# A change to a kernel

A Trainium2 kernel in raw Bass. Each change is traced through the code before it is run; then its result is given, and at the end why.

## The inputs

From the reference program:

~~~python
kernel_name = 'mk_adaln_d1_jaxref_r8_897bd7'
~~~

The reference program's inputs, by name, type and shape:

~~~text
L0_attn_x: float32 [8, 1024, 128]
L0_attn_Wq: float32 [512, 128]
L0_attn_Wk: float32 [512, 128]
L0_attn_Wv: float32 [1024, 128]
L0_attn_Wg: float32 [1024, 128]
L0_attn_Wo: float32 [128, 1024]
L0_attn_gn_weight: float32 [1024]
L0_attn_gn_bias: float32 [1024]
L0_ffn_W_r: float32 [128, 128]
L0_ffn_W_k: float32 [128, 128]
L0_ffn_W_v: float32 [128, 128]
L0_ffn_mu_r: float32 [128]
L0_ffn_mu_k: float32 [128]
L0_c: float32 [8, 128]
L0_wmod: float32 [128, 768]
~~~

## The kernel

This version passes the check below. Parts that the changes do not touch are left out, as marked.

~~~python
from contextlib import ExitStack
import numpy as np
import concourse.bass as bass
from concourse import mybir
F32 = mybir.dt.float32
F32R = mybir.dt.float32r
ALU = mybir.AluOpType
ACT = mybir.ActivationFunctionType
AXIS = mybir.AxisListType
P = 128
B, T, C = 8, 1024, 128
H, D, V = 8, 64, 128
PAIRS = H // 2
HALF = P // 2
QUARTER = D // 4
GC = 4
NCHUNK = B * T // P
NGROUP = NCHUNK // GC
CB = T // P
GB = CB // GC
W = GC * P
EPS = 1e-5
MID = T // 2
EARLY = 5
NX, NHT, NQ, NN, NY, NS = 7, 4, 2, 2 * GC, 4, 3
RING = 5
HOLD = {'mod_cols': 3, 'mod_gates': 3, 'nT0': 0, 'nT1': -1, 'q': 3, 'k': 1, 'v': 0, 'kT': 1, 'S': 2, 'gate': 0, 'n': 2, 'r': 2, 'ffn_k': 2, 'ffn': 1}
LAST, PARTS = NGROUP - 1, 2
# ... lines 29 to 35 stand in the diff
    "ffn_out", "ffn_psum", "gate", "gate_psum", "gate_clips", "gate_rows", "gates0", "gates1", "gates_psum", "gates_stored",
    "gn_mu", "gn_rstd", "gn_scale", "gn_var", "h2T", "h2T_edge", "hT_hi", "hT_lo", "h_full", "kT", "k_act",
    "k_odd0", "k_odd1", "k_psum", "last_apply", "last_delta", "last_ffn_out", "last_ffn_psum", "last_h2T",
    "last_heads", "last_k_act", "last_k_psum", "last_mix_k", "last_mix_r", "last_mv", "last_n1T", "last_neg",
    "last_out", "last_product", "last_r_psum", "last_r_tanh", "last_relu", "last_residual", "last_rstd",
    "last_scaled", "last_shift", "last_stats", "last_var", "last_y", "ln_apply0", "ln_apply1", "ln_mv0",
# ... lines 42 to 48 stand in the diff
    "w_mod", "w_qk", "w_qk_hi", "w_qk_lo", "w_v", "w_v_centred", "w_v_hi", "w_partners_hi", "w_partners_lo", "w_v_lo", "wffn_v",
    "wo_gated", "x0", "x1", "x2", "x3", "x4", "x5", "x6", "y", "zero_column",
)
PARTNERS = [(n + QUARTER) % (2 * QUARTER) for n in range(2 * QUARTER)]
def constants():
    inv_freq = (np.float32(1.0) / np.float32(10000.0) ** (np.arange(0, D, 2, dtype=np.float32) / np.float32(D)))
    angle = (np.arange(T, dtype=np.float32)[:, None] * inv_freq.astype(np.float32)[None, :]).astype(np.float32)
    cos, sin = np.cos(angle), np.sin(angle)
    tables = np.stack([np.concatenate([cos, cos], 1), np.concatenate([-sin, sin], 1)])
    tables = tables.reshape(2, T, 2, 2, QUARTER).transpose(0, 1, 3, 2, 4).reshape(2, T, D)
    cosines, sines = (table.reshape(T, 2, 2, QUARTER)[:, :, 1, :] for table in tables)
    rotary_q = np.concatenate([tables, tables], 2).transpose(2, 0, 1)
    rotary_q[:, 1, :] = rotary_q[:, 1, :].reshape(-1, len(PARTNERS), T)[:, PARTNERS, :].reshape(P, T)
    rotary_q = rotary_q.reshape(P, 2 * T)
    gamma = 1.0 - np.exp2(-5.0 - np.arange(H, dtype=np.float64))
# ... lines 64 to 72 left out
def build(nc, x, xT, cT, w_mod, w_qkT, w_gT, w_vT, w_oT, norm_wb, w_ffnT, ffn_mu, const, const_q, out):
    with ExitStack() as ctx:
        def sb(name, shape, dt=F32):
            return ctx.enter_context(nc.sbuf_tensor(name, shape, dt))
# ... lines 77 to 87 left out
        ident = const_part(P)
# ... lines 89 to 102 left out
        silu_c = sb("silu_c", [P, B])
        gates = sb("gates", [P, 2, 2 * C])
        gate_rows = sb("gate_rows", [B, 2 * C])
        gate_pos = sb("gate_pos", [B, 2 * C])
        mod_cols = sb("mod_cols", [P, 4, B])
        minus_half = sb("minus_half", [P, 1])
        eps = sb("eps", [P, 1])
        warm = sb("warm", [P, 1])
        v_mean = sb("v_mean", [P, H])
        ln_stats = sb("ln_stats", [P, 2, GC, 6])
        ln_mv = sb("ln_mv", [P, 2, GC, 2])
        ln_var = sb("ln_var", [P, 2, GC])
        ln_neg = sb("ln_neg", [P, 2, GC])
        ln_rows = sb("ln_rows", [P, 2, 2, GC])
# ... lines 117 to 122 stand in the diff
        rot_k = sb("rot_k", [P, 2, H, D])
        sin_k = sb("sin_k", [P, H, D])
        k_odd = sb("k_odd", [P, 2, PAIRS, D])
        kT = sb("kT", [P, PAIRS, P])
        turned = sb("turned", [P, W])
        swapped = sb("swapped", [P, W])
        qT = sb("qT", [P, NQ, PAIRS, W])
        S = sb("S", [P, NS, PAIRS, V])
        v = sb("v", [P, 2, 2, PAIRS, V])
        A = sb("A", [P, 2, PAIRS, HALF])
        gn_sum = sb("gn_sum", [P, 2, 2, PAIRS])
        gn_var = sb("gn_var", [P, 2, 2, PAIRS])
        gn_rstd = sb("gn_rstd", [P, 2, 2, PAIRS])
        N = sb("N", [P, NN, 2, PAIRS, V])
# ... lines 137 to 144 left out
        r_tanh = by(GC, mix_r[:, :])
# ... lines 146 to 154 left out
        written_rows = nc.dram_tensor("written_rows", (2, 2, W), F32, kind="Internal").ap()
# ... lines 156 to 158 left out
        sem = {}
# ... lines 160 to 164 left out
            def wait_ge(self, name, value):
                if value > self.at.get(name, 0):
                    self.at[name] = value
                    self.e.wait_ge(sem[name], value)
        bank_of = {}
# ... lines 170 to 173 left out
        def heads_of(i):
            return (by(PAIRS, out_bank[:, :]), by(PAIRS, bank_of["heads", i])) if i in SPARE else [o[:, :, :] for o in O]
        def banks_before(i):
            return max((j + 1 for j in range(i) if (j in SPARE) == (i in SPARE)), default=0)
        def due(t, every, many, first=0):
            return (t // every,) if t % every == 0 and first <= t // every < many else ()
# ... lines 180 to 183 left out
        def from_halves(pair, which, n):
            return pair[:, :, which * W // 2:(which + 1) * W // 2].rearrange("p h (n t) -> p h n t", n=n)
        def in_halves(blocks):
            return blocks.rearrange("p n (h t) -> p h n t", h=2)
        def states(i, half):
            return (2 * CB - 1) * (i // CB) + 2 * (i % CB) + half
        def swapped_keys(i):
            return "k_odd%d" % (i % 2), 32 * (i // 2 + 1)
        def stored(g):
            return "out%d" % (g % NX), 16 * (g // NX + (PARTS if g == LAST else 1))
        def gated(n):
            return ("y", n + 1) if n < LAST * H else ("last_y", n - LAST * H + 1)
        def chunks_of(part):
            return slice(part * PJ, (part + 1) * PJ)
        def tokens_of(part, shift=0):
            return slice(part * PW + shift, (part + 1) * PW + shift)
        def outs(g):
# ... lines 201 to 207 stand in the diff
            return ("tables%d" % c, 16) if c < EARLY_TABLES else ("late_tables", 16 * (CB - EARLY_TABLES))
        def loaded(g):
            return "x%d" % (g % NX), 16 * (g // NX + 1)
        def with_partners(w):
            return w.rearrange("c (a n q) -> c a n q", n=2, q=QUARTER)
        steps = range(-62, NCHUNK + 5)
        block = ctx.enter_context(nc.Block())
        @block.tensor
        def _(e):
            at = Passed(e)
            def take_bank(what, *free, adjoining=1):
                ready = [n for n in range(RING + 1 - adjoining) if not held & set(range(n, n + adjoining))]
                first = min(ready, key=lambda n: sorted(taken[n:n + adjoining], reverse=True))
                for n in range(first, first + adjoining):
                    for name, value in released.get(n, ()):
                        at.wait_ge(name, value)
                    released[n] = free
                    taken[n] = max(takes) + HOLD.get(what[0], 0)
                    takes.append(max(takes) + 1)
                bank_of[what] = ring[:, first:first + adjoining, :] if adjoining > 1 else ring[:, first, :]
                return bank_of[what]
            def hold_heads(i):
# ... lines 230 to 234 left out
                bank_of["heads", i] = ring[:, n, :]
# ... lines 236 to 240 left out
            def take_two(what, *free):
                pair = take_bank(what, *free, adjoining=2)
# ... lines 243 to 251 left out
            def transpose_halves(pair, at_column, tokens):
                for half, bank in enumerate(pair):
                    rows = halves(half)
                    done = e.transpose(bank[:, at_column:at_column + HALF], tokens[rows, :], ident[rows, rows])
                return done
            def mod_columns():
                bank = take_bank("mod_cols", ("mod_cols", 1))
# ... lines 259 to 263 left out
            def mod_gates():
                bank = bank_of["mod_gates"] = out_bank
# ... lines 266 to 269 left out
            def project_q_pair(p):
                cols = slice(p * P, (p + 1) * P)
                bank = take_bank(("q", p), ("cos_q", p + 1))
# ... lines 273 to 278 left out
                bank = bank_of["q_partners", p] = O[p % 2][:, :, :].rearrange("p n v -> p (n v)")
                split_matmul(bank, [mix_k[s][:, cols] for s in ("hi", "lo")], h_parts(0)).then_inc(sem["proj_q"])
            def warm_up(n):
                zeros = h2T[:, 0, 1:1 + P]
                at.wait_ge("zero_column", 1)
                for _ in range(n):
                    matmul(out_bank[:, 0:P], zeros, zeros, True, True)
            def keep_busy(bank, n, wide):
                data = wqk["hi"][:, 0:W] if wide else ident
                for _ in range(n):
                    matmul(bank[:, 0:W if wide else P], data[:, 0:P], data, True, True)
            def transpose_n(g, which):
                free = ("h_full", g + 1), ("h2T", g + 1)
                bank = take_bank((f"nT{which}", g), free[which])
                at.wait_ge("const", 16)
                for j in range(GC):
# ... lines 295 to 300 stand in the diff
                bank = take_bank(("q", m), ("cos_q", m + 1))
                at.wait_ge("w_qk_lo", 1)
                at.wait_ge("hT_hi", g + 1)
                at.wait_ge("hT_lo", g + 1)
                split_matmul(bank[:, :], [wqk[s][:, cols] for s in ("hi", "lo")], h_parts(g)).then_inc(sem["proj_q"])
            def project_k(i):
                g, j = divmod(i, GC)
                bank = take_bank(("k", i), ("sin_k", i + 1))
                at.wait_ge("w_qk_lo", 1)
                at.wait_ge("hT_hi", g + 1)
                at.wait_ge("hT_lo", g + 1)
                split_matmul(bank[:, :], h_parts(g, slice(j * P, (j + 1) * P)), [wqk[s][:, H * D:2 * H * D] for s in ("hi", "lo")]
                             ).then_inc(sem["proj_k"])
            def project_v(i, odd):
                g, j = divmod(i, GC)
                cols = slice(odd * W, (odd + 1) * W)
                bank = take_bank(("v", odd, i), ("v_" + "EO"[odd], i + 1))
# ... lines 318 to 322 left out
            def transpose_k(i):
                pair = take_two(("kT", i), ("A_E", i + 1), ("A_O", i + 1))
                at.wait_ge("rot_k", i + 1)
                flat = rot_k[:, i % 2, :, :].rearrange("p h d -> p (h d)")
# ... lines 327 to 329 left out
            def state(i):
                new = [take_bank(("S", half, i), ("S", states(i, half) + 1)) for half in range(1 if last(i) else 2)]
                at.wait_ge("rot_k", i + 1)
# ... lines 333 to 335 left out
                for n in range(PAIRS):
                    for half, bank in enumerate(new):
                        for odd in range(2):
                            rows = halves(half ^ odd)
                            keys = k_odd[rows, i % 2, n, :] if odd else rot_k[rows, i % 2, 2 * n, :]
                            done = matmul(bank[halves(odd), n * V:(n + 1) * V], keys, v[rows, i % 2, odd, n, :], True, True)
                done.then_inc(sem["state"])
            def queries(i, odd, n, half):
                g, j = divmod(i, GC)
                return qT[halves(odd), g % NQ, n, j * P + half * HALF:j * P + (half + 1) * HALF]
            def scores(i):
                at.wait_ge("qT", PAIRS * (i // GC + 1))
                at.wait_ge("kT", i + 1)
                for n in range(PAIRS):
                    for half in range(2):
                        for odd in range(2):
                            bank = bank_of["kT", i][halves(half ^ odd), odd, W // 2 + n * HALF:W // 2 + (n + 1) * HALF]
                            done = matmul(bank, kT[halves(odd), n, halves(half)], queries(i, odd, n, half), True, True)
                done.then_inc(sem["scores"])
            def attend(i):
# ... lines 356 to 365 left out
                for n in range(PAIRS):
                    for half in range(2):
                        for odd in range(2):
                            rows = halves(half ^ odd)
                            done = matmul(heads[odd][halves(half), n, :], A[rows, odd, n, :], v[rows, i % 2, odd, n, :],
# ... lines 371 to 383 left out
            def project_gate(n):
                g, h = divmod(n, H)
                cols = slice(h * V, (h + 1) * V)
                bank = take_bank(("gate", n), ("gate", n + 1))
                at.wait_ge("w_g_lo", 1)
                split_matmul(bank[:, :], [wg[s][:, cols] for s in ("hi", "lo")], h_parts(g)).then_inc(sem["gate_psum"])
            def turn_heads(m):
                g, n = divmod(m, PAIRS)
                pair = take_two(("n", m), ("last_scaled", 2 * PARTS) if m == NCHUNK - 1 else ("scaled", 2 * m + 2))
# ... lines 393 to 397 left out
            def project_out(n):
                g, h = divmod(n, H)
                if h == 0:
                    at.wait_ge("n_E", max(SPARE) + 1)
                    at.wait_ge("residual", g)
# ... lines 403 to 417 left out
            def last_transpose(part):
                bank = take_bank(("last_nT", part), ("last_h2T", part + 1))
                for j in range(PJ):
                    at.wait_ge("last_apply", PJ * part + j + 1)
                    done = e.transpose(bank[:, j * P:(j + 1) * P], normed[:, PJ * part + j, :], ident)
                done.then_inc(sem["last_n1T"])
            def last_r(part):
                bank = take_bank(("last_r", part), ("last_r_tanh", part + 1))
# ... lines 426 to 430 left out
            def last_k(part):
                bank = take_bank(("last_k", part), ("last_relu", part + 1))
                at.wait_ge("last_mix_k", part + 1)
                matmul(bank[:, 0:PW], wffn[:, 1, :], last_mixed["k"][:, tokens_of(part)], True, True).then_inc(sem["last_k_psum"])
            def last_ffn(part):
                bank = take_bank(("last_ffn", part), ("last_product", part + 1))
# ... lines 437 to 442 left out
            def project_r(g):
                bank = take_bank(("r", g), ("r_tanh", g + 1))
# ... lines 445 to 448 left out
                done.then_inc(sem["r_psum"])
            def project_ffn_k(g):
                bank = take_bank(("ffn_k", g), ("relu", g + 1))
# ... lines 452 to 455 left out
            def project_ffn_out(g):
                bank = take_bank(("ffn", g), ("product", g + 1))
# ... lines 458 to 478 left out
            scores(0)
# ... lines 480 to 486 left out
            scores(1)
# ... lines 488 to 496 left out
            scores(2)
# ... lines 498 to 506 left out
            scores(3)
# ... lines 508 to 517 left out
            scores(4)
# ... lines 519 to 526 left out
            for step in steps:
# ... lines 528 to 537 left out
                for i in due(step, 1, NCHUNK, 5):
                    scores(i)
# ... lines 540 to 545 left out
                for g in due(step - 13, GC, LAST - 1):
                    project_ffn_out(g)
                for m in due(step + 4, 1, NCHUNK, 9):
                    project_q(m)
                for i in due(step + 1, 1, NCHUNK, 6):
                    project_v(i, 1)
                for i in due(step - 4, 1, NCHUNK, 1):
                    project_gate(2 * i)
                for i in due(step + 1, 1, NCHUNK, 6):
                    project_v(i, 0)
                for g in due(step - 10, GC, LAST):
                    transpose_n(g, 1)
                for i in due(step - 4, 1, NCHUNK, 1):
                    project_gate(2 * i + 1)
                for i in due(step + 2, 1, NCHUNK, 7):
# ... lines 561 to 566 stand in the diff
            project_out(2 * (NCHUNK - 2) + 1)
            project_ffn_k(LAST - 1)
            last_out(0)
            last_out(1)
            project_r(LAST - 1)
            project_ffn_out(LAST - 1)
            at.wait_ge("n_O", NCHUNK)
            keep_busy(O[1][:, :, :].rearrange("p n v -> p (n v)"), 5, True)
            last_transpose(0)
            keep_busy(O[1][:, :, :].rearrange("p n v -> p (n v)"), 4, True)
            last_transpose(1)
            last_k(0)
            last_r(0)
            last_k(1)
            last_ffn(0)
# ... lines 582 to 584 left out
        def _(e):
            at = Passed(e)
            def split_w(name, raw_w, parts):
                e.activation(parts["hi"][:, :], raw_w, ACT.Copy).then_inc(sem[name + "_hi"])
            def scale_v_mean():
                at.wait_ge("v_sum", 1)
                e.activation(v_mean[:, :], v_mean[:, :], ACT.Copy, scale=1.0 / V).then_inc(sem["v_mean"])
            def round_w_v(odd):
                cols = slice(odd * W, (odd + 1) * W)
                at.wait_ge("w_v_centred", 1 if odd else 2)
                e.activation(wv["hi"][:, cols], raw_vc[:, cols], ACT.Copy).then_inc(sem["w_v_hi"])
            def split_w_g():
                at.wait_ge("w_g", 16)
                split_w("w_g", raw_g, wg)
            def scale_norm():
                at.wait_ge("gn_mu", 32)
                e.activation(gn[:, 0, :], gn[:, 0, :], ACT.Copy, scale=float(np.sqrt(V))).then_inc(sem["gn_scale"])
            def norm_apply(g, which):
                at.wait_ge(f"ln_shift{which}", g + 1)
                at.wait_ge("n0T", min(g + NORM_AHEAD, BY_ROWS) if which else g)
                at.wait_ge("n1T", g if which else g - NORM_AHEAD + 1)
# ... lines 606 to 620 stand in the diff
                e.activation(hT["hi"][:, g % NHT, :], h_full[:, :], ACT.Copy).then_inc(sem["hT_hi"])
            def copy_v(i, odd):
                eo = "EO"[odd]
                at.wait_ge("proj_v_" + eo, i + 1)
                at.wait_ge("o", i - 1)
                at.wait_ge("state", i - 1)
                if odd:
                    for half in range(2):
                        done = e.activation(v[halves(half), i % 2, 1, :, :], by(PAIRS, bank_of["v", odd, i][halves(1 - half), :]), ACT.Copy)
                    done.then_inc(sem["v_O"])
                else:
                    e.activation(v[:, i % 2, 0, :, :], by(PAIRS, bank_of["v", odd, i][:, :]), ACT.Copy).then_inc(sem["v_E"])
            def copy_kT(i):
                at.wait_ge("T_k", i + 1)
                at.wait_ge("scores", i)
                e.activation(in_halves(kT[:, :, :]), from_halves(bank_of["kT", i], 0, PAIRS), ACT.Copy).then_inc(sem["kT"])
# ... lines 637 to 651 left out
            def gate_silu(n):
                at.wait_ge("gate_psum", n + 1)
                at.wait_ge(*gated(n - 2))
                e.activation(gate[:, n % 2, :], bank_of["gate", n][:, :], ACT.Silu).then_inc(sem["gate"])
            def scale_head(n):
# ... lines 657 to 660 left out
                e.activation(in_halves(by(GC, y[:, n % NY, :])), from_halves(bank_of["n", n // 2], n % 2, GC), ACT.Identity, bias=gn[:, 1, h:h + 1],
                             scale=gn[:, 0, h:h + 1]).then_inc(sem["scaled"])
            def modulate2(g):
# ... lines 664 to 668 left out
                e.activation(h2T[:, half, 1:1 + W], bank_of["nT1", g], ACT.Identity, bias=mod_cols[:, 2, b:b + 1],
                             scale=mod_cols[:, 3, b:b + 1]).then_inc(sem["h2T"])
                if half:
                    at.wait_ge("h2T", g)
                    e.activation(h2T[:, half, 0:1], h2T[:, half - 1, W:W + 1], ACT.Copy).then_inc(sem["h2T_edge"])
            def act_r(g):
                at.wait_ge("r_psum", g + 1)
                e.activation(r_tanh, by(GC, bank_of["r", g][:, :]), ACT.Tanh, scale=0.5).then_inc(sem["r_tanh"])
            def round_w_k():
                at.wait_ge("w_ffn", 32)
                e.activation(wk["hi"][:, :], wffn[:, 1, :], ACT.Copy).then_inc(sem["w_k_hi"])
            def round_w_partners():
                at.wait_ge("w_qk", 16)
                e.activation(with_partners(mix_k["hi"][:, :]), with_partners(raw_qk[:, 0:H * D])[:, :, ::-1, :], ACT.Copy
                             ).then_inc(sem["w_partners_hi"])
            def round_mix(g):
                at.wait_ge("proj_q", PAIRS)
                at.wait_ge("mix_k", g + 1)
                at.wait_ge("k_psum", g)
                e.activation(mix_k["hi"][:, :], delta[:, :], ACT.Copy).then_inc(sem["mix_k_hi"])
            def act_k(g):
                at.wait_ge("k_psum", g + 1)
                e.activation(k_act[:, :], bank_of["ffn_k", g][:, :], ACT.Relu).then_inc(sem["relu"])
                at.wait_ge("relu", g + 1)
# ... lines 693 to 696 left out
            def last_apply(part):
                at.wait_ge("last_shift", part + 1)
                at.wait_ge("n0T", BY_ROWS)
                at.wait_ge("n1T", LAST)
                for j in range(GC)[chunks_of(part)]:
                    e.activation(normed[:, j, :], X[:, LAST % NX, j, :], ACT.Identity, bias=ln_shift[:, 1, j:j + 1],
                                 scale=ln_rstd[:, 1, j:j + 1]).then_inc(sem["last_apply"])
            def last_scale(part):
                these = chunks_of(part)
                for n in LAST_HEADS:
# ... lines 707 to 709 left out
                    turned_head = from_halves(bank_of["n", NCHUNK - 1], n % 2, GC)
                    e.activation(in_halves(by(GC, y[:, n % NY, :])[:, these, :]), turned_head[:, :, these, :], ACT.Identity,
                                 bias=gn[:, 1, h:h + 1], scale=gn[:, 0, h:h + 1]).then_inc(sem["last_scaled"])
            def last_edge():
                at.wait_ge("mix_k", LAST - 1)
                at.wait_ge("h2T", LAST)
                e.activation(h2T[:, 1, 0:1], h2T[:, 0, W:W + 1], ACT.Copy).then_inc(sem["h2T_edge"])
            def last_modulate(part):
                at.wait_ge("last_n1T", part + 1)
                e.activation(h2T[:, 1, tokens_of(part, 1)], bank_of["last_nT", part][:, 0:PW], ACT.Identity,
                             bias=mod_cols[:, 2, B - 1:B], scale=mod_cols[:, 3, B - 1:B]).then_inc(sem["last_h2T"])
            def last_relu(part):
                at.wait_ge("last_k_psum", part + 1)
                e.activation(last_mixed["k"][:, tokens_of(part)], bank_of["last_k", part][:, 0:PW], ACT.Relu).then_inc(sem["last_relu"])
            def last_act_r(part):
                at.wait_ge("last_r_psum", part + 1)
                e.activation(last_tanh[:, chunks_of(part), :], by(PJ, bank_of["last_r", part][:, 0:PW]), ACT.Tanh, scale=0.5
# ... lines 727 to 738 left out
            norm_apply(0, 0)
# ... lines 740 to 749 left out
            norm_apply(1, 0)
# ... lines 751 to 765 left out
            norm_apply(2, 0)
# ... lines 767 to 781 left out
            for step in steps:
# ... lines 783 to 785 left out
                    square(i, 1)
                for g in due(step - 12, GC, LAST - 1):
                    act_r(g)
                for i in due(step + 2, 1, NCHUNK, 6):
                    copy_v(i, 1)
                for i in due(step - 3, 1, NCHUNK, 1):
                    gate_silu(2 * i)
                for i in due(step + 2, 1, NCHUNK, 6):
                    copy_v(i, 0)
                for g in due(step - 9, GC, LAST):
                    modulate2(g)
                for i in due(step - 3, 1, NCHUNK, 1):
                    gate_silu(2 * i + 1)
                for g in due(step + 6, GC, NGROUP, 3):
# ... lines 800 to 811 stand in the diff
                    scale_head(2 * i)
                for i in due(step - 3, 1, NCHUNK - 1, 1):
                    scale_head(2 * i + 1)
                for g in due(step - 9, GC, LAST):
                    round_mix(g)
            last_scale(0)
            last_scale(1)
            act_k(LAST - 1)
            act_r(LAST - 1)
            last_edge()
            last_apply(0)
            last_modulate(0)
            last_apply(1)
            last_modulate(1)
# ... lines 826 to 829 left out
        def _(e):
# ... lines 831 to 839 left out
            def mod_columns():
                bank = bank_of["mod_cols"]
                at.wait_ge("mod_cols_psum", 1)
                for n in range(4):
                    done = e.tensor_scalar(mod_cols[:, n, :], bank[:, n * B:(n + 1) * B], float(n % 2), None, ALU.add)
                done.then_inc(sem["mod_cols"])
            def mod_gates():
                raw = bank_of["mod_gates"][0:B, 0:2 * C]
                rows = gate_rows[:, :]
                at.wait_ge("gates_psum", 1)
                e.tensor_scalar(gate_pos[:, :], raw, 0.25, None, ALU.max).then_inc(sem["gate_clips"])
                e.tensor_scalar(rows, raw, -0.25, None, ALU.min).then_inc(sem["gate_clips"])
                at.wait_ge("gate_clips", 1)
                e.scalar_tensor_tensor(out=gate_pos[:, :], in0=raw, scalar=0.0, in1=gate_pos[:, :], op0=ALU.is_ge,
                                       op1=ALU.mult)
                at.wait_ge("gate_clips", 2)
                e.scalar_tensor_tensor(out=rows, in0=raw, scalar=0.0, in1=rows, op0=ALU.is_lt,
                                       op1=ALU.mult).then_inc(sem["gate_clips"])
                at.wait_ge("gate_clips", 3)
                e.tensor_tensor(rows, gate_pos[:, :], rows, ALU.add).then_inc(sem["gate_rows"])
            def ffn_weights(b):
                at.wait_ge(*gates_of(b))
                at.wait_ge("w_ffn", 32)
                at.wait_ge("ffn_psum", GB * (b - 1))
                e.scalar_tensor_tensor(out=wffn_v[:, b % 2, :], in0=wffn[:, 2, :], scalar=0.5, in1=gates[:, b % 2, C:2 * C],
                                       op0=ALU.mult, op1=ALU.mult).then_inc(sem["wffn_v"])
            def norm_stats(g, which):
                if which == 0:
                    at.wait_ge(*loaded(g))
                else:
                    at.wait_ge("residual", g + 1)
                at.wait_ge(*normed_by(g, which))
                at.wait_ge(f"ln_shift{which}", g)
                for j in range(GC):
                    e.bn_stats(ln_stats[:, which, j, :], X[:, g % NX, j, :]).then_inc(sem[f"ln_stats{which}"])
                for j in range(GC):
                    at.wait_ge(f"ln_stats{which}", GC * g + j + 1)
                    done = e.bn_aggr(ln_mv[:, which, j, :], ln_stats[:, which, j, :])
                done.then_inc(sem[f"ln_mv{which}"])
            def full_h(g):
                b = g // GB
                at.wait_ge("n0T", g + 1)
                if g == 0:
                    at.wait_ge("mod_cols", 1)
                at.wait_ge("hT_lo", g)
                e.tensor_scalar(h_full[:, :], bank_of["nT0", g], mod_cols[:, 1, b:b + 1], mod_cols[:, 0, b:b + 1],
                                ALU.mult, ALU.add).then_inc(sem["h_full"])
            def apply_rows(g):
                b = g // GB
                at.wait_ge("rows_read", 32 * (g - BY_ROWS + 1))
                at.wait_ge("hT_lo", g)
                e.scalar_tensor_tensor(out=h_full[:, :], in0=x_turned[:, :], scalar=mod_cols[:, 1, b:b + 1], in1=row_of[:, 0, :],
                                       op0=ALU.mult, op1=ALU.mult).then_inc(sem["rows_applied"])
# ... lines 893 to 896 left out
            def rotate_q_pair(p):
                at.wait_ge("const_q0", 16)
                at.wait_ge("proj_q", p + 1)
                at.wait_ge("qT", p - 1)
                e.tensor_tensor((turned, swapped)[p % 2][:, :], bank_of["q_partners", p], rotary_q[:, 1, 0:W], ALU.mult
                                ).then_inc(sem["sin_q"])
                e.tensor_tensor(qT[:, 0, p, :], bank_of["q", p][:, :], rotary_q[:, 0, 0:W], ALU.mult).then_inc(sem["cos_q"])
            def rotate_q(m):
                g, p = divmod(m, PAIRS)
                tokens = slice((g % GB) * W, (g % GB + 1) * W)
                bank = bank_of["q", m]
                at.wait_ge("const_q%d" % (g % GB), 16)
                at.wait_ge("proj_q", m + 1)
                at.wait_ge("qT", PAIRS)
# ... lines 911 to 913 left out
                e.tensor_tensor(qT[:, g % NQ, p, :], bank[:, :], rotary_q[:, 0, tokens], ALU.mult).then_inc(sem["cos_q"])
                at.wait_ge("sin_q", m + 1)
                at.wait_ge("qT", m)
                e.stream_shuffle(swapped[:, :], turned[:, :], PARTNERS).then_inc(sem["swapped"])
            def rotate_k(i):
                c, bank = i % CB, bank_of["k", i]
# ... lines 920 to 929 left out
                e.tensor_tensor(in_quarters(rot_k[:, i % 2, :, :]), k, cos.broadcast_to([P, 2 * H, 2, QUARTER]), ALU.mult
                                ).then_inc(sem["cos_k"])
                at.wait_ge("rot_k", i)
                e.tensor_tensor(in_quarters(sin_k[:, :, :]), k[:, :, ::-1, :], sin.broadcast_to([P, 2 * H, 2, QUARTER]),
                                ALU.mult).then_inc(sem["sin_k"])
            def mask(i, odd):
                eo = "EO"[odd]
                at.wait_ge("scores", i + 1)
                at.wait_ge("attend", i)
                e.tensor_tensor(A[:, odd, :, :], by(PAIRS, bank_of["kT", i][:, odd, W // 2:W]),
                                causal.unsqueeze(1).broadcast_to([P, PAIRS, HALF]), ALU.mult).then_inc(sem["A_" + eo])
            def add_state(i):
                for half in range(1 if last(i) else 2):
                    k = states(i, half)
                    new, old = S[:, k % NS, :, :], S[:, (k - 1) % NS, :, :]
                    added = by(PAIRS, bank_of["S", half, i][:, :])
# ... lines 946 to 963 left out
            def residual(g):
                xg = X[:, g % NX, :, :]
                at.wait_ge("out_head", H * (g + 1))
                e.tensor_tensor(xg, xg, by(GC, out_bank[:, :]), ALU.add).then_inc(sem["residual"])
# ... lines 968 to 986 left out
            def ffn_product(g):
                at.wait_ge("ffn_psum", g + 1)
                at.wait_ge("r_tanh", g + 1)
                e.scalar_tensor_tensor(out=product, in0=r_tanh, scalar=1.0, in1=by(GC, bank_of["ffn", g][:, :]),
                                       op0=ALU.add, op1=ALU.mult).then_inc(sem["product"])
            def last_gate(n):
                at.wait_ge("gate", n + 1)
                at.wait_ge("scaled", n + 1)
# ... lines 995 to 1020 left out
            def last_mix(part):
# ... lines 1022 to 1024 left out
                at.wait_ge("hT_hi", NGROUP)
                at.wait_ge("hT_lo", NGROUP)
                at.wait_ge("swapped", NCHUNK - PAIRS)
                at.wait_ge("qT", NCHUNK)
# ... lines 1029 to 1037 left out
            def last_product(part):
# ... lines 1039 to 1042 left out
                e.scalar_tensor_tensor(out=last_products[:, these, :], in0=last_tanh[:, these, :], scalar=1.0,
                                       in1=by(PJ, bank_of["last_ffn", part][:, 0:PW]), op0=ALU.add,
# ... lines 1045 to 1050 left out
            full_h(0)
# ... lines 1052 to 1065 left out
            full_h(1)
# ... lines 1067 to 1087 left out
            full_h(2)
# ... lines 1089 to 1100 left out
            for step in steps:
# ... lines 1102 to 1105 left out
                for g in due(step + 10, GC, NGROUP, 4):
# ... lines 1107 to 1117 left out
                for i in due(step, 1, NCHUNK, 5):
                    mask(i, 0)
                for i in due(step - 1, 1, NCHUNK, 5):
                    sum_squares(i, 0)
                for i in due(step - 1, 1, NCHUNK, 5):
                    sum_squares(i, 1)
                for i in due(step, 1, NCHUNK, 5):
                    add_state(i)
                for i in due(step - 5, 1, NCHUNK - 2, NCHUNK - GC):
                    last_gate(2 * i)
                for i in due(step - 5, 1, NCHUNK - 1, NCHUNK - GC):
                    last_gate(2 * i + 1)
                for g in due(step - 13, GC, LAST - 1):
                    ffn_product(g)
                for m in due(step + 4, 1, NCHUNK, 9):
# ... lines 1133 to 1138 stand in the diff
                    norm_heads(i, 1)
                for i in due(step + 2, 1, NCHUNK, 7):
                    rotate_k(i)
                for g in due(step - 8, GC, LAST):
                    residual(g)
            last_heads(0)
            last_heads(1)
            last_residual(0)
            last_stats(0)
            last_residual(1)
            last_stats(1)
            ffn_product(LAST - 1)
            last_mix(0)
            last_mix(1)
# ... lines 1153 to 1157 left out
        def _(e):
            at = Passed(e)
            def norm_rstd(g, which):
                at.wait_ge(f"ln_mv{which}", g + 1)
                at.wait_ge(*normed_by(g, which))
                e.tensor_tensor(ln_var[:, which, :], ln_mv[:, which, :, 1], eps[:, :].broadcast_to([P, GC]), ALU.add
                                ).then_inc(sem[f"ln_var{which}"])
                e.tensor_scalar(ln_neg[:, which, :], ln_mv[:, which, :, 0], -1.0, None, ALU.mult)
                at.wait_ge(f"ln_var{which}", g + 1)
                e.tensor_tensor(ln_rstd[:, which, :], ln_var[:, which, :], minus_half[:, :].broadcast_to([P, GC]), ALU.pow
                                ).then_inc(sem[f"ln_rstd{which}"])
                at.wait_ge(f"ln_rstd{which}", g + 1)
                e.tensor_tensor(ln_shift[:, which, :], ln_neg[:, which, :], ln_rstd[:, which, :], ALU.mult
                                ).then_inc(sem[f"ln_shift{which}"])
# ... lines 1172 to 1177 left out
                                with_partners(mix_k["hi"][:, :]).bitcast(F32), ALU.subtract).then_inc(sem["w_partners_lo"])
            def centre_w_v(odd):
                at.wait_ge("hT_lo", 1)
                cols, heads = slice(odd * W, (odd + 1) * W), slice(odd * PAIRS, (odd + 1) * PAIRS)
                at.wait_ge("v_mean", 1)
                e.tensor_tensor(by(PAIRS, raw_vc[:, cols]), by(PAIRS, raw_v[:, cols]),
                                v_mean[:, heads].unsqueeze(2).broadcast_to([P, PAIRS, V]), ALU.subtract).then_inc(sem["w_v_centred"])
            def split_w_g():
                at.wait_ge("w_g_hi", 1)
                e.tensor_tensor(wg["lo"][:, :], raw_g, wg["hi"][:, :].bitcast(F32), ALU.subtract).then_inc(sem["w_g_lo"])
            def low_h(g):
                at.wait_ge("h_full", g + 1)
                at.wait_ge("hT_hi", g + 1)
                e.tensor_tensor(hT["lo"][:, g % NHT, :], h_full[:, :], hT["hi"][:, g % NHT, :].bitcast(F32), ALU.subtract
# ... lines 1192 to 1198 stand in the diff
                at.wait_ge(*gates_of(b))
                at.wait_ge("w_ffn", 32)
                at.wait_ge("out_head", H * (GB * b - 1) + (half + 1) * PAIRS)
                e.tensor_tensor(wo_gated[:, these, :], wo[:, these, :],
                                gates[:, b % 2, 0:C].unsqueeze(1).broadcast_to([P, PAIRS, C]), ALU.mult).then_inc(sem["wo_gated"])
            def rotate_q(m):
                g, p = divmod(m, PAIRS)
                q = qT[:, g % NQ, p, :]
                if g == 0:
                    at.wait_ge("cos_q", m + 1)
                    at.wait_ge("sin_q", m + 1)
                    e.tensor_tensor(q, q, (turned, swapped)[m % 2][:, :], ALU.subtract).then_inc(sem["qT"])
                else:
                    at.wait_ge("swapped", m - PAIRS + 1)
                    e.tensor_tensor(q, q, swapped[:, :], ALU.add).then_inc(sem["qT"])
            def rotate_k(i):
                turned, sin = (a.rearrange("p h (k n d) -> p n (h k) d", k=2, n=2) for a in (rot_k[:, i % 2, :, :], sin_k[:, :, :]))
# ... lines 1216 to 1218 left out
                done.then_inc(sem["rot_k"])
# ... lines 1220 to 1229 left out
            def gate_head(n):
                at.wait_ge("gate", n + 1)
                at.wait_ge("scaled", n + 1)
# ... lines 1233 to 1299 left out
            for step in steps:
                for g in due(step + 7, GC, NGROUP, 3):
                    low_h(g)
                for g in due(step + 8, GC, NGROUP, BY_ROWS):
# ... lines 1304 to 1320 left out
                for g in due(step + 13, GC, NGROUP, 4):
# ... lines 1322 to 1332 left out
        def _(e):
            at = Passed(e)
            def load_x(g):
                if g >= NX:
                    at.wait_ge(*stored(g - NX))
                e.dma_start(X[:, g % NX, :, :], x_rows[g]).then_inc(sem["x%d" % (g % NX)], 16)
            def store(g):
                at.wait_ge("ffn_out", g + 1)
                e.dma_start(out_rows[g], X[:, g % NX, :, :]).then_inc(sem["out%d" % (g % NX)], 16)
            def swap_k(i):
                at.wait_ge("rot_k", i + 1)
                at.wait_ge("state", i - 1)
                for half in range(2):
                    odd_heads = rot_k[halves(1 - half), i % 2, :, :].rearrange("p (n e) d -> p n e d", e=2)[:, :, 1, :]
                    e.dma_start(k_odd[halves(half), i % 2, :, :], odd_heads).then_inc(sem["k_odd%d" % (i % 2)], 16)
# ... lines 1348 to 1353 stand in the diff
                e.dma_start(row_of[:, :, :], written_rows[g % 2].unsqueeze(0).broadcast_to([P, 2, W])).then_inc(sem["rows_read"], 16)
            def load_tables(c):
                columns = const[:, n_const + c * H * D:n_const + (c + 1) * H * D]
                e.dma_start(key_tables[:, c, :, :, :].rearrange("p k h d -> p (k h d)"), columns).then_inc(sem[tables(c)[0]], 16)
            def load_rotary(g):
                tokens = slice(g * W, (g + 1) * W)
                e.dma_start(rotary_q[:, :, tokens], const_q.rearrange("p (k t) -> p k t", k=2)[:, :, tokens]).then_inc(sem["const_q%d" % g], 16)
            def store_gates():
                at.wait_ge("gate_rows", 1)
                e.dma_start(stored_rows, gate_rows[:, :]).then_inc(sem["gates_stored"], 16)
            def load_gates(b):
                at.wait_ge("gates_stored", 16)
                at.wait_ge("wo_gated", 2 * (b - 1))
                at.wait_ge("wffn_v", b - 1)
                e.dma_start(gates[:, b % 2, :], stored_rows[b:b + 1, :].broadcast_to([P, 2 * C])).then_inc(sem["gates%d" % (b % 2)], 16)
# ... lines 1369 to 1383 left out
            swap_k(0)
            load_rotary(1)
            load_x(2)
            load_tables(3)
            swap_k(1)
            for n in range(3, NX):
                load_x(n)
                load_tables(n + 1)
            store_gates()
            swap_k(2)
            swap_k(3)
            load_gates(0)
            for step in steps:
                for g in due(step + 64, GC, NGROUP, 7):
# ... lines 1398 to 1409 stand in the diff
                    load_gates(b)
            for part in range(PARTS):
                last_store(part)
            for g in range(NGROUP - NX, NGROUP):
                at.wait_ge(*stored(g))
def kernel(L0_attn_x, L0_attn_Wq, L0_attn_Wk, L0_attn_Wv, L0_attn_Wg, L0_attn_Wo, L0_attn_gn_weight,
           L0_attn_gn_bias, L0_ffn_W_r, L0_ffn_W_k, L0_ffn_W_v, L0_ffn_mu_r, L0_ffn_mu_k, L0_c, L0_wmod):
    import concourse.bacc as bacc
    from concourse.bass_utils import run_bass_kernel_spmd
    def a(v):
        return np.asarray(v)
    def quarters(w):
        return w.reshape(H, 2, 2, QUARTER, C).transpose(0, 2, 1, 3, 4).reshape(H * D, C)
    lay = np.ascontiguousarray
# ... lines 1424 to 1446 left out
~~~

## The check

Each version is built for the chip and then run in the instruction-level simulator with its race detector on. The run must end, and the outputs must be finite and agree with the reference within bounds. A version can fail by a data race, a semaphore race, a deadlock, NaN or inf, wrong values, a read of memory that it has not written, or a refusal by the build. The simulator fills memory that was never written with NaN and refuses most reads of bytes that still belong to an earlier tile. The race detector takes semaphore waits and drains, with what follows from them, as order. Queue order serves between TensorE's matmuls and transposes, except in the row-tile case below; on another engine it does not order a compute instruction's write after an earlier compute instruction's read, whatever the distance. It also counts as data races, when nothing orders them, two engines on one PSUM bank and 32-partition quadrant, reads included; two matmuls from different row tiles of one tiling mode into one bank and quadrant; and two Pool instructions in which different Q7 cores both read or both write the same 16 partitions, the cores being counted from each operand's start partition. A wait on an engine's compute instruction covers its earlier compute instructions. Most reads of SBUF or PSUM bytes last written under another tensor's name are refused, padding included.

## Change 1, to the kernel above

~~~diff
--- before.py
+++ after.py
@@ -29,7 +29,7 @@
 PJ, PW = GC // PARTS, W // PARTS
 LAST_HEADS = 2 * NCHUNK - 2, 2 * NCHUNK - 1
 NORM_AHEAD = 4
-BY_ROWS = 3
+BY_ROWS = 4
 EARLY_TABLES = 4
 SEMAPHORES = (
     "A_E", "A_O", "S", "T_k", "attend", "cond", "const", "const_q0", "const_q1", "cos_k", "cos_q", "delta",
@@ -42,7 +42,7 @@
     "ln_mv1", "ln_rstd0", "ln_rstd1", "ln_shift0", "ln_shift1", "ln_stats0", "ln_stats1", "ln_var0", "ln_var1",
     "mix_k", "mix_k_hi", "mix_k_lo", "mix_r", "mod_cols", "mod_cols_psum", "n0T", "n1T", "nT_psum", "n_E",
     "n_O", "o", "out0", "out1", "out2", "out3", "out4", "out5", "out6", "out_head", "product", "proj_k",
-    "proj_q", "proj_v_E", "proj_v_O", "qT", "r_psum", "r_tanh", "relu", "residual", "rot_k", "rows_applied", "rows_read", "rows_scaled", "rows_written", "scaled", "scores",
+    "proj_q", "proj_v_E", "proj_v_O", "qT", "r_psum", "r_tanh", "relu", "residual", "rot_k", "rows_applied", "rows_act", "rows_read", "rows_written", "scaled", "scores",
     "silu_c", "sin_k", "sin_q", "small_consts", "sq_E", "sq_O", "state", "sum_E", "sum_O",
     "swapped", "tables0", "tables1", "tables2", "tables3", "late_tables", "v_E",
     "v_O", "v_mean", "v_sum", "w_ffn", "w_g", "w_g_hi", "w_g_lo", "w_k_hi", "w_k_lo",
@@ -117,6 +117,7 @@
         ln_rstd, ln_shift = ln_rows[:, :, 0, :], ln_rows[:, :, 1, :]
         row_of = sb("row_of", [P, 2, W])
         x_turned = sb("x_turned", [P, W])
+        rows = sb("rows", [2 * GC, P])
         normed = sb("normed", [P, GC, C])
         h_full = sb("h_full", [P, W])
         hT = {s: sb("hT_" + s, [P, NHT, W], F32R) for s in ("hi", "lo")}
@@ -201,7 +202,11 @@
             banks = [by(GC, out_bank[:, :]), O[0][:, :, :] if g == LAST else by(GC, out_bank[:, :])]
             return [banks[j // PJ][:, j, :] for j in range(GC)]
         def normed_by(g, which):
-            return ("rows_written", 16 * (g - BY_ROWS)) if which == 0 and g > BY_ROWS else ("ln_apply%d" % which, GC * g)
+            return ("n0T", g) if which == 0 and g > BY_ROWS else ("ln_apply%d" % which, GC * g)
+        def copied_rows(g):
+            return 2 * (g - BY_ROWS) + 1
+        def scaled_rows(g):
+            return 2 * (g - BY_ROWS) + 2
         def gates_of(b):
             return "gates%d" % (b % 2), 16 * (b // 2 + 1)
         def tables(c):
@@ -295,6 +300,10 @@
                     at.wait_ge(f"ln_apply{which}", GC * g + j + 1)
                     done = e.transpose(bank[:, j * P:(j + 1) * P], normed[:, j, :], ident)
                 done.then_inc(sem[f"n{which}T"])
+            def turn_rows(g):
+                bank = take_bank(("rows", g), ("rows_act", copied_rows(g)))
+                at.wait_ge("ln_shift0", g + 1)
+                e.transpose(bank[0:2 * GC, 0:P], ln_rows[:, 0, :, :].rearrange("p k j -> p (k j)"), ident).then_inc(sem["n0T"])
             def project_q(m):
                 g, p = divmod(m, PAIRS)
                 cols = slice(p * P, (p + 1) * P)
@@ -561,6 +570,10 @@
                     project_k(i)
                 for g in due(step - 12, GC, LAST - 1):
                     project_ffn_k(g)
+                for g in due(step + 5, GC, BY_ROWS, 3):
+                    transpose_n(g, 0)
+                for g in due(step + 9, GC, NGROUP, BY_ROWS):
+                    turn_rows(g)
                 for i in due(step - 5, 1, NCHUNK - 1):
                     project_out(2 * i)
             turn_heads(NCHUNK - 1)
@@ -606,15 +619,15 @@
                 for j in range(GC):
                     e.activation(normed[:, j, :], X[:, g % NX, j, :], ACT.Identity, bias=ln_shift[:, which, j:j + 1],
                                  scale=ln_rstd[:, which, j:j + 1]).then_inc(sem[f"ln_apply{which}"])
-            def write_rows(g):
-                at.wait_ge("ln_shift0", g + 1)
-                e.dma_start(written_rows[g % 2].rearrange("k (j p) -> p (k j)", p=P), ln_rows[:, 0, :, :].rearrange("p k j -> p (k j)"),
-                            allow_slow_non_contiguous=True).then_inc(sem["rows_written"], 16)
+            def copy_rows(g):
+                at.wait_ge("n0T", g + 1)
+                at.wait_ge("rows_written", 16 * (g - BY_ROWS))
+                e.activation(rows[:, :], bank_of["rows", g][0:2 * GC, 0:P], ACT.Copy).then_inc(sem["rows_act"])
             def scale_rows(g):
                 b = g // GB
                 at.wait_ge("rows_read", 32 * (g - BY_ROWS + 1))
                 e.activation(row_of[:, 1, :], row_of[:, 1, :], ACT.Identity, bias=mod_cols[:, 0, b:b + 1],
-                             scale=mod_cols[:, 1, b:b + 1]).then_inc(sem["rows_scaled"])
+                             scale=mod_cols[:, 1, b:b + 1]).then_inc(sem["rows_act"])
             def round_h(g):
                 at.wait_ge("h_full", g + 1)
                 at.wait_ge("gate_psum", H * (g - NHT + 1))
@@ -800,12 +813,14 @@
                     round_h(g)
                 for g in due(step - 11, GC, LAST - 1):
                     act_k(g)
-                for g in due(step + 11, GC, NGROUP, BY_ROWS):
-                    write_rows(g)
+                for g in due(step + 7, GC, BY_ROWS, 3):
+                    norm_apply(g, 0)
                 for g in due(step + 8, GC, NGROUP, BY_ROWS):
                     scale_rows(g)
                 for g in due(step - 8, GC, LAST):
                     norm_apply(g, 1)
+                for g in due(step + 10, GC, NGROUP, BY_ROWS):
+                    copy_rows(g)
                 for i in due(step + 2, 1, NCHUNK, 6):
                     copy_kT(i)
                 for i in due(step - 3, 1, NCHUNK - 1, 1):
@@ -1133,6 +1148,8 @@
                     rotate_q(m)
                 for i in due(step - 1, 1, NCHUNK, 4):
                     norm_heads(i, 0)
+                for g in due(step + 5, GC, BY_ROWS, 3):
+                    full_h(g)
                 for g in due(step + 6, GC, NGROUP, BY_ROWS):
                     apply_rows(g)
                 for i in due(step - 1, 1, NCHUNK, 4):
@@ -1192,7 +1209,7 @@
                                 ).then_inc(sem["hT_lo"])
             def add_rows(g):
                 at.wait_ge("rows_applied", g - BY_ROWS + 1)
-                at.wait_ge("rows_scaled", g - BY_ROWS + 1)
+                at.wait_ge("rows_act", scaled_rows(g))
                 e.tensor_tensor(h_full[:, :], h_full[:, :], row_of[:, 1, :], ALU.add).then_inc(sem["h_full"])
             def gate_weights(b, half):
                 these = slice(half * PAIRS, (half + 1) * PAIRS)
@@ -1348,6 +1365,9 @@
             def load_turned(g):
                 at.wait_ge("rows_applied", g - BY_ROWS)
                 e.dma_start(x_turned[:, :], xT[:, g * W:(g + 1) * W]).then_inc(sem["rows_read"], 16)
+            def write_rows(g):
+                at.wait_ge("rows_act", copied_rows(g))
+                e.dma_start(written_rows[g % 2].rearrange("k (j p) -> (k j) p", p=P), rows[:, :]).then_inc(sem["rows_written"], 16)
             def spread_rows(g):
                 at.wait_ge("rows_written", 16 * (g - BY_ROWS + 1))
                 at.wait_ge("h_full", g)
@@ -1398,12 +1418,14 @@
                     load_x(g)
                 for g in due(step + 37, GC, LAST):
                     store(g)
-                for g in due(step + 60, GC, NGROUP, BY_ROWS):
+                for g in due(step + 61, GC, NGROUP, BY_ROWS):
                     spread_rows(g)
-                for g in due(step + 60, GC, NGROUP, BY_ROWS):
+                for g in due(step + 61, GC, NGROUP, BY_ROWS):
                     load_turned(g)
                 for i in due(step + 55, 1, NCHUNK, 4):
                     swap_k(i)
+                for g in due(step + 62, GC, NGROUP, BY_ROWS):
+                    write_rows(g)
                 for b in due(step + 52, 1, 2, 1):
                     load_gates(b)
                 for b in due(step + 58, CB, B, 2):
~~~

### Trace

1. The hunks, in order.
- BY_ROWS goes from 3 to 4, so group 3 leaves the row path.
- Semaphore `rows_scaled` becomes `rows_act`.
- New SBUF tensor `rows` [8, 128] F32.
- `normed_by` returns `("n0T", g)` for g > 4 on which=0. `copied_rows` = 2(g-4)+1 and `scaled_rows` = 2(g-4)+2 are added.
- TensorE gains `turn_rows(g)`: a ring bank, and n0T.
- The TensorE loop gains `transpose_n(3, 0)` and `turn_rows`.
- On ScalarE, the `write_rows` DMA becomes `copy_rows`, and `scale_rows` increments `rows_act`.
- The ScalarE loop gains `norm_apply(3, 0)` and `copy_rows`, and loses `write_rows`.
- The VectorE loop gains `full_h(3)`.
- Pool `add_rows` waits on `rows_act`.
- SP gains `write_rows`; `spread_rows` and `load_turned` move one step earlier.

2. Shapes. NGROUP = 16 and W = 512. `ln_rows[:, 0, :, :]` flattens to [128, 8]. The transpose against the 128x128 `ident` gives [8, 128] fp32 in `bank[0:2 * GC, 0:P]`, inside one bank. ScalarE may read PSUM. The DMA reads SBUF `rows` and writes DRAM as `(k j) p`; k steps 512 and j steps 128, so they merge. All 8x128 elements are written by `copy_rows` before the DMA. Growth is 512 bytes per partition; the total cannot be formed. Legal.

3. Does `rows_act` mix two meanings? `copy_rows(g)` is at ScalarE step 4g-10 and `scale_rows(g)` at 4g-8: steps 6, 8, 10, 12, and so on. One engine increments in the order copy 4 (1), scale 4 (2), copy 5 (3), scale 5 (4). The last pair is 23 and 24. The numbering holds.

4. Reuse of `rows`, DRAM and `row_of`.
- `copy_rows(g)` waits `rows_written` 16(g-4), so the earlier DMA has read `rows`.
- `write_rows(6)` reuses DRAM slot 0. It waits `rows_act` 5, behind `scale_rows(5)`, which waited `rows_read` 64, so `spread_rows(4)` is complete.
- `spread_rows(g)` waits `h_full` g, after `add_rows(g-1)`.
- These close by their waits.

5. `normed` and `h_full`. `norm_apply(3, 0)` waits n0T 3. `norm_apply(g, 1)` waits n0T min(g+4, 4) = 4, past `transpose_n(3, 0)`. `full_h(3)` waits `hT_lo` 3. `add_rows(4)` follows `rows_applied` 1, which VectorE issues after `full_h(3)`. No race here.

6. Who waits on `ln_apply0` 16? `normed_by(4, 0)`: 4 > 4 is false, so it returns `("ln_apply0", 16)`. Before the change it was `("rows_written", 16)`, met by `write_rows(3)` at ScalarE step 1. Now the value comes only from the fourth activation of `norm_apply(3, 0)`, placed by `due(step + 7, GC, BY_ROWS, 3)`: step+7 = 12, ScalarE step 5. Waiters are `norm_stats(4, 0)` on VectorE and `norm_rstd(4, 0)` on Pool.

7. Where is `norm_stats(4, 0)`? The VectorE loop body from `mask(i, 0)` to `residual` is printed and holds no `norm_stats`, so its loop call lies before `mask(i, 0)`. The header `for g in due(step + 10, GC, NGROUP, 4):` gives g=4 at step 6; its body is left out. The timing supports that reading: the old `write_rows(4)`, needing `ln_shift0` 5, sat at ScalarE step 5, and ScalarE runs one step label ahead (`project_v(i)` at TensorE step i-1, `copy_v(i)` at ScalarE step i-2). On this reading VectorE stops early in step 6, before `mask(6, 0)`, until `norm_apply(3, 0)` has run.

8. What must ScalarE finish first in step 5? After `square(i, 1)`, the printed order is `copy_v(7, 1)`, `gate_silu(4)`, `copy_v(7, 0)`, `gate_silu(5)`, then the new `norm_apply(3, 0)`. `copy_v(7, 0)` waits `proj_v_E` 8, from `project_v(7, 0)` at TensorE step 6 (`due(step + 1, ...)`). `gate_silu(5)` waits `gate_psum` 6, from `project_gate(5)`, also TensorE step 6. Both come after `scores(6)` in TensorE's queue.

9. Can TensorE reach `project_v(7, 0)` without VectorE's step 6? `scores(6)` writes into the two ring banks of `("kT", 6)`, whose release is `("A_E", 7), ("A_O", 7)`. `A_E` 7 is `mask(6, 0)`, behind the stalled `norm_stats(4, 0)`. RING is 5, so three banks remain. Let max(takes) be m before the pair: with HOLD 1 the pair gets m+1 and m+2, and max becomes m+2.

Then `q` 10 gets m+2+3 = m+5, v(odd) 7 gets m+3, and gate 4 gets m+4, using the three older banks. The next take, v(even) 7, picks the minimum, m+1: the first kT bank. It waits `A_E` 7 and `A_O` 7.

10. Could the left-out takes rescue it? `S` takes two banks with HOLD 2. After kT they would get m+4 and m+5, so a kT bank is reached sooner. If they come before it, one of the following takes meets an `S` bank whose release is `add_state(6)`, also on VectorE step 6 after the stall, or a kT bank. A held heads bank shrinks the ring further. Taking kT 6 a whole step earlier would make `project_v(6, 0)` wait on `mask(6)` ahead of `scores(6)`, which the passing version excludes. No arrangement gives TensorE a free bank through `project_gate(5)`.

11. The cycle: `norm_stats(4, 0)` waits for `norm_apply(3, 0)`. That is queued behind `copy_v(7, 0)`, which waits for `project_v(7, 0)`. That waits for `mask(6, 0)`, which is queued behind `norm_stats(4, 0)`. The Trainium skill gives VectorE and ScalarE strict FIFO queues, and matmuls stay in program order, so nothing bypasses it.

12. Remaining places. `round_h(3)` at ScalarE step 6 waits for `full_h(3)` at VectorE step 7, fed by `transpose_n(3, 0)` late in TensorE step 7. The preceding gate and v releases come before `round_h(3)` on ScalarE, so that chain would close. For g=5, `norm_stats` waits n0T 5 at VectorE step 10, while `turn_rows(4)` is at TensorE step 7; there is slack. Only g=4 is tight.

13. Weighing: buffers, counts and shapes are consistent, and no race was found. The fault is the one boundary wait of group 4, now tied to an activation about four steps later than the old producer. It holds on every schedule if the `due(step + 10, ...)` body is `norm_stats(g, 0)`, which is the one unseen link. The forecast is that the engines stop around step 6.

Verdict before the run: it deadlocks (chance of passing: 14 in 100).

### Result

The version deadlocked.

~~~text
DeadlockException: Deadlock detected!
simulate(): machine quiescent with 5 timeline(s) still parked — deadlock:
  Core 0: DVE waits for ACT, ACT waits for PE, PE waits for DVE.
  Core 0: DVE is stuck at I-11257 (EventSemaphore, just before kernel.py:889): ln_apply0 (Sem161) is 12 and must be >= 16. ACT I-9260 (Activation, kernel.py:620) would add 1, but comes 9 instructions after I-9247, where ACT is stuck; 3 more instructions would add to it.
  Core 0: ACT is stuck at I-9247 (EventSemaphore, just before kernel.py:642): proj_v_O (Sem197) is 7 and must be >= 8. PE I-859 (Matmult, kernel.py:250) would add 1, but comes 3 instructions after I-856, where PE is stuck; 56 more instructions would add to it.
  Core 0: PE is stuck at I-856 (EventSemaphore, just before kernel.py:250): A_E (Sem100) is 6 and must be >= 7. DVE I-11273 (TensorTensor, kernel.py:954) would add 1, but comes 11 instructions after I-11257, where DVE is stuck; 57 more instructions would add to it.
  Core 0: SP is stuck at I-15455 (EventSemaphore, just before kernel.py:1364): rot_k (Sem203) is 8 and must be >= 9. PL I-13999 (TensorTensor, kernel.py:1235) would add 1, but comes 10 instructions after I-13983, where PL is stuck; 55 more instructions would add to it.
  Core 0: PL is stuck at I-13983 (EventSemaphore, just before kernel.py:1241): sum_E (Sem217) is 5 and must be >= 6. DVE I-11276 (TensorReduce, kernel.py:972) would add 1, but comes 13 instructions after I-11257, where DVE is stuck; 58 more instructions would add to it.
~~~

## Trying a fix

Steps 6, 7 and 11 found it: VectorE needs `ln_apply0` 16 and has 12. ScalarE is stuck on `proj_v_O` 8, at `copy_v(7, 1)`, earlier than step 8's `copy_v(7, 0)`; TensorE needs `A_E` 7. `norm_apply(3, 0)` must precede that copy, at the old `write_rows(3)` step.

~~~diff
--- before.py
+++ after.py
@@ -814,5 +814,5 @@
                 for g in due(step - 11, GC, LAST - 1):
                     act_k(g)
-                for g in due(step + 7, GC, BY_ROWS, 3):
+                for g in due(step + 11, GC, BY_ROWS, 3):
                     norm_apply(g, 0)
                 for g in due(step + 8, GC, NGROUP, BY_ROWS):
~~~

`norm_apply(3, 0)` moves to ScalarE step 1, where `write_rows(3)` already met `ln_shift0` 4; `n0T` 3 likely comes before the loop. `normed` then waits for `transpose_n(3, 0)`, and its next writer waits for `n0T` 4. No count or space changes. The remaining risk is step 7: `full_h(3)` feeds `round_h(3)` and `low_h(3)`, and `turn_rows(4)` takes another ring bank, amid left-out lines. Passing is more likely than not. Chance of passing: 80 in 100.

The patched version passed the check.

The pass confirms that `norm_apply(3, 0)` at ScalarE step 1 breaks the wait cycle, and that step 7 has room for `full_h(3)` and `turn_rows(4)` among the left-out takes; the patched version was not run on a chip. The patch cures the fault: it changes a place in the queue and no wait. It keeps the whole change; `normed` only holds group 3 for longer. That `n0T` 3 comes before the loop was marked as likely, from left-out lines.

## Why change 1 failed

The deciding rule is a wait cycle across in-order queues, shown by the code and the message. The Trainium skill makes ScalarE and VectorE strict FIFO and keeps MATMULs in program order, so a chip would hang too (not run). Before the change, group 4's boundary wait was `rows_written` 16, from a DMA issued at ScalarE step 1, ahead of every copy that needs TensorE step 6.

The trace in hindsight. Steps 6 and 7 decided it: the wait on `ln_apply0` 16 ahead of `mask(6, 0)`.

Step 9 is false in "using the three older banks" and in "The next take, v(even) 7": PE is stuck before the odd projection's increment, so v(odd) 7 already met the bank waiting for `A_E` 7. It counted without the left-out takes; step 10 allowed for this with "a kT bank is reached sooner". Step 11 names a later link in "queued behind `copy_v(7, 0)`, which waits for `project_v(7, 0)`": the code has that wait, but the message stops ACT before it, at `copy_v(7, 1)`.

Step 7's placement of `norm_stats(4, 0)` rested on a left-out loop body; I-11257, ahead of I-11273, settles it. Step 6's list of waiters is incomplete: `transpose_n(3, 0)` also waits for `ln_apply0` 16, at j = 3, though it is not in the cycle. Step 12's expectation that the chain through `round_h(3)` closes agrees with the pass of the patched version, which leaves those places as they were.

To carry over. When a threshold such as `BY_ROWS` moves one group to another path, evaluate each helper's wait at the boundary group, find the new producer's place in its queue, and check whether that producer needs work queued behind the waiter.
